# A change to a kernel

A Trainium2 kernel in raw Bass. Each change is traced through the code before it is run; then its result is given, and at the end why.

## The inputs

From the reference program:

~~~python
kernel_name = 'mk_rec_standalone_d1_rec_r8_705aee'
_drawn_inputs = setup_inputs
def setup_inputs(seed: int=0):
    np.random.seed(seed)
    _w = jnp.asarray
    def _rec_inputs():
        import jax
        import jax.numpy as jnp
        _rk = jax.random.key(seed)
        r_input = jax.random.randint(jax.random.fold_in(_rk, 1), (512, 200), 23, 149997, jnp.int32)
        return r_input
    r_input = _rec_inputs()
    def _L0_rec_setup():
        import jax, jax.numpy as jnp
        import numpy as np
        NTOKEN = 18750
        NINP = 64
        NHID = 2 * NINP
        NEDGE = 300000
        B, L = (64, 200)
        def gcn_conv(x, W, b, src, dst, n):
            h = x @ W
            deg = jnp.zeros((n,), h.dtype).at[dst].add(1.0) + 1.0
            dinv = jax.lax.rsqrt(deg)
            norm = dinv[src] * dinv[dst]
            agg = jax.ops.segment_sum(h[src] * norm[:, None], dst, num_segments=n)
            return agg + h * (dinv * dinv)[:, None] + b
        key = jax.random.key(seed)
        ks = jax.random.split(key, 8)
        def xavier(k, shape):
            scale = (2.0 / (shape[0] + shape[1])) ** 0.5
            return scale * jax.random.normal(k, shape, jnp.float32)
        emb = xavier(ks[0], (NTOKEN, NINP)).at[0].set(0.0)
        W1 = xavier(ks[1], (NINP, NHID))
        b1 = jnp.zeros((NHID,), jnp.float32)
        W2 = xavier(ks[2], (NHID, NINP))
        b2 = jnp.zeros((NINP,), jnp.float32)
        edge_index = jax.random.randint(ks[3], (2, NEDGE), 0, NTOKEN, dtype=jnp.int32).astype(jnp.int64)
        inp = jax.random.randint(ks[4], (B, L), 0, NTOKEN, dtype=jnp.int32).astype(jnp.int64)
        input_timestamp = jax.random.randint(ks[5], (B, L), 0, 37500, dtype=jnp.int32).astype(jnp.int64)
        return {'emb': emb, 'W1': W1, 'b1': b1, 'W2': W2, 'b2': b2, 'input': inp, 'input_timestamp': input_timestamp, 'edge_index': edge_index}
    _L0_rec_all = _L0_rec_setup()
    _L0_rec_in = {k: v for k, v in _L0_rec_all.items() if k in ('emb', 'W1', 'b1', 'W2', 'b2', 'input_timestamp', 'edge_index')}
    del _L0_rec_all
    return {'r_input': r_input, 'L0_rec_emb': _L0_rec_in['emb'], 'L0_rec_W1': _L0_rec_in['W1'], 'L0_rec_b1': _L0_rec_in['b1'], 'L0_rec_W2': _L0_rec_in['W2'], 'L0_rec_b2': _L0_rec_in['b2'], 'L0_rec_input_timestamp': _L0_rec_in['input_timestamp'], 'L0_rec_edge_index': _L0_rec_in['edge_index']}
def setup_inputs(seed=0):
    import zlib
    import numpy as np
    out = dict(_drawn_inputs(seed))
    spreads = {'L0_rec_b1': (0.0, 0.1), 'L0_rec_b2': (0.0, 0.1)}
    factors = {'L0_rec_emb': 8.0, 'L0_rec_W1': 8.0}
    for name, (base, spread) in spreads.items():
        noise = np.random.default_rng([zlib.crc32(name.encode()), seed]).standard_normal(out[name].shape)
        drawn = base * np.exp(spread * noise) if base else spread * noise
        out[name] = jnp.asarray(drawn.astype(out[name].dtype))
    for name, factor in factors.items():
        out[name] = (out[name] * factor).astype(out[name].dtype)
    return out
~~~

## The kernel

This version passes the check below. Parts that the changes do not touch are left out, as marked.

~~~python
from contextlib import ExitStack
import concourse.bass as bass
from concourse import mybir
ALU = mybir.AluOpType
ACT = mybir.ActivationFunctionType
AX = mybir.AxisListType
F32 = mybir.dt.float32
BF16 = mybir.dt.bfloat16
I32 = mybir.dt.int32
I16 = mybir.dt.int16
P = 128
NODES, F, HID, EDGES = 18750, 64, 128, 300000
# ... lines 13 to 15 left out
LAST = NODES - 1
# ... lines 17 to 19 left out
RCOLS = -(-RT // ROUND) * ROUND
FILL = 25
BLOCKS = -(-NODES // P)
BB = 8
NBATCH = 19
PADB = BB * NBATCH
FULLB = NODES // P
TAIL = NODES - FULLB * P
PARTS = 3
ROW = PARTS * F
ARENA = 260 * ROW
CHUNKS, SB = 5, 16
COLS = (1 << SB) // P
ALL = CHUNKS * COLS
# ... lines 34 to 41 left out
HH = 8
TT = 4
HALVES = EC // HH
HU = 6
SUP, SPE, ST = 4, 24, 68
ZB0 = SPE * SUP
ZB = BLOCKS - ZB0
ZT, ZLAST = 18, 10
# ... lines 50 to 53 left out
TQ = -(-PT // P)
BT = 4
FBS = BLOCKS - SUP + 1
FBMAX = (FBS * FBS - 1) * ((1 << 15) + 1)
SBT = ST // BT
NB = SPE * SBT
NPAIR = NB // 2
# ... lines 61 to 63 left out
def gcn_program(nc, r_input, emb, w1, b1, w2, b2, edges, out):
# ... lines 65 to 71 stand in the diff
        def sb(name, shape, dt):
            return ctx.enter_context(nc.sbuf_tensor(name, shape, dt))
        def sem(name):
            return ctx.enter_context(nc.semaphore(name))
        arena = sb("arena", [P, ARENA], BF16)
        xtab = arena[:, 0:PADB * ROW]
        xtab4 = xtab.rearrange("p (b a f) -> p b a f", a=PARTS, f=F)
        acc = arena[:, PADB * ROW:PADB * ROW + 2 * PADB * F].bitcast(F32)
        acc3 = acc.rearrange("p (b f) -> p b f", f=F)
# ... lines 81 to 90 left out
        rel = temp[:, ALL + 2 * TQ * P:ALL + 2 * TQ * P + TQ * P // 2].bitcast(I16)
# ... lines 92 to 107 left out
        grow = steps_oh[:, :, 0:BT * ROW]
        dwin = oh[:, :, :].rearrange("p h e -> p (h e)")[:, 0:2 * BT * SUP * P].rearrange("p (s t e) -> p s t e", s=2, t=BT)
# ... lines 110 to 115 stand in the diff
        sidx = sb("sidx", [P, DT], I32)
        free = res[:, :, :].rearrange("p n f -> p (n f)")
# ... lines 118 to 127 left out
        ends_i = sb("ends_i", [P, TQ], I32)
        ends_h = sb("ends_h", [P, TQ], BF16)
        ends_f = sb("ends_f", [P, TQ], F32)
# ... lines 131 to 138 stand in the diff
        diff = sb("diff", [P, P], F32)
        stepsum = sb("stepsum", [P, PADB], F32)
        colf = sb("colf", [P, P], F32)
        rowf = sb("rowf", [P, 1], F32)
        ident = sb("ident", [P, P], F32)
# ... lines 144 to 149 stand in the diff
        w1t = sb("w1t", [HID, P], F32)
# ... lines 151 to 153 left out
        b2r = sb("b2r", [P, F], F32)
        w12 = sb("w12", [P, P], F32)
        c12 = sb("c12", [P, F], F32)
# ... lines 157 to 170 left out
        lrow = sb("lrow", [P, F], F32)
        fill = zring[:, :, :].rearrange("p u f -> p (u f)")[:, 0:2 * FILL * F].bitcast(F32)
# ... lines 173 to 179 left out
        psum = [ctx.enter_context(nc.psum_tensor(f"ps{i}", [P, 512], F32)) for i in range(8)]
        pg = psum[0:2]
        py = [psum[2:4], psum[4:6]]
        pz = psum[6:8]
        emb_in = sem("emb_in")
# ... lines 185 to 197 left out
        root = sem("root")
# ... lines 199 to 205 stand in the diff
        turned = sem("turned")
        ev_dve = sem("ev_dve")
        ev_act = sem("ev_act")
        key_out = sem("key_out")
        sources_ready = sem("sources_ready")
        rel_ready = sem("rel_ready")
        rel_out = sem("rel_out")
        ends_ready = sem("ends_ready")
        bc = sem("bc")
        sorted_ready = sem("sorted_ready")
        srow_in = [sem(f"srow_in{s}") for s in range(2)]
        s_ready = sem("s_ready")
        gmm = sem("gmm")
        evac = sem("evac")
        d_ready = sem("d_ready")
        ymm = sem("ymm")
        y_evac = sem("y_evac")
        gathered = [sem(f"gathered{u}") for u in range(ZT)]
        zmm = sem("zmm")
        z_evac = sem("z_evac")
# ... lines 226 to 233 left out
        x_mm = sem("x_mm")
# ... lines 235 to 252 stand in the diff
        out_idx = sem("out_idx")
# ... lines 254 to 256 left out
        block = ctx.enter_context(nc.Block())
# ... lines 258 to 264 stand in the diff
        for k in range(1, SB + 1):
# ... lines 266 to 300 left out
        final, spare = cur, other
        SORT_STEPS = done
# ... lines 303 to 306 left out
        EV = [(sum(t[2] for t, d in zip(turns[:n], BY_DVE) if d), sum(t[2] for t, d in zip(turns[:n], BY_DVE) if not d))
              for n in range(len(turns) + 1)]
# ... lines 309 to 314 stand in the diff
            return x.rearrange("p (b f) -> p b f", f=F)
# ... lines 316 to 324 left out
        def _(sp):
            for n, side in ((1, dst_raw), (0, src_raw)):
                sp.dma_start(side[:, 0:EFULL], edges[n][0:EFULL * P].rearrange("(p j) -> p j", p=P)).then_inc(edge_in, 16)
            sp.dma_start(w1s[:, :], w1).then_inc(w_in, 16)
            sp.dma_start(w2s[:, :], w2).then_inc(w_in, 16)
            sp.dma_start(b1s[:, :], b1.rearrange("(h a) -> h a", a=1)).then_inc(w_in, 16)
            sp.dma_start(b2r[:, :], b2.rearrange("(a f) -> a f", a=1).to_broadcast([P, F])).then_inc(w_in, 16)
            sp.dma_start(req[:, :], r_input.rearrange("a b -> (a b)").rearrange("(p t) -> p t", p=P)).then_inc(req_in, 16)
            sp.wait_ge(const, 1)
            for n, side in ((1, dst_raw), (0, src_raw)):
                sp.dma_start(side[0:EREST, EFULL:EFULL + 1],
# ... lines 336 to 368 stand in the diff
            sp.wait_ge(filled, 16)
        @block.gpsimd
        def _(pool):
# ... lines 372 to 377 left out
            for k in range(SB):
# ... lines 379 to 384 left out
                pool.iota(dst, pattern=[d for d in pattern if d[1] > 1], base=0, channel_multiplier=0,
# ... lines 386 to 411 stand in the diff
                    many = pool.value_load(flag[0:1, 0:1], min_val=0, max_val=1)
                with pool.If(many >= 1):
                    pool.wait_ge(x_begin, layer + 1)
                    pool.dma_start(k_a, saved).then_inc(x_keys, 16)
                    with pool.Fori(0, ALL) as t:
# ... lines 417 to 431 stand in the diff
                for q in range(QG):
# ... lines 433 to 438 left out
                for q in range(QG):
                    with pool.If(most > r * ROUND + q * OG):
                        pool.wait_ge(got[q], (r + 1) * (16 * OG))
                        pool.sem_inc(held, 1)
# ... lines 443 to 447 left out
                for q in range(QG):
                    with pool.If(most > r * ROUND + q * OG):
                        pool.wait_ge(put[q], (r + 1) * (16 * OG))
                        pool.sem_inc(held, 1)
                pool.sem_inc(round_done, 1)
        @block.scalar
        def _(act):
            act.wait_ge(nlo_ready, 1)
            act.activation(first_sign[:, :], nlo[:, 0:1], ACT.Sign)
            with act.Fori(0, HALVES // HU) as i:
                for s in range(HU // 3):
# ... lines 459 to 461 left out
                                                   bias=nlo[:, bass.ds(i * (HU * HH) + ((3 * s + 2) * HH + t), 1)])
# ... lines 463 to 482 stand in the diff
                    if what != "from_l":
                        for c in range(turns[n_turn][2]):
                            to = dst[:, c * COLS:(c + 1) * COLS]
                            if k == SB + 1 and c == 4:
                                to = k_e[:, :]
                            if k == SB + 3 and c:
                                to = turns[n_turn][1][:, c * COLS:(c + 1) * COLS]
# ... lines 490 to 514 stand in the diff
                act.wait_ge(picked, 1)
# ... lines 516 to 518 left out
        def _(pe):
            visits = Count(pe, "pe_visits")
            pe.sem_inc(hist_mm, HFREE)
            pe.sem_inc(ymm, FREE)
            pe.sem_inc(zmm, ZT)
            pe.wait_ge(const, 2)
            pe.wait_ge(w_in, 64)
            pe.transpose(psum[6][:, 0:F], w1s[:, :], ident[0:F, 0:F]).then_inc(setup_mm, 1)
# ... lines 527 to 529 left out
            def count_half(bank, h, n, steps=None):
                blk = oh[:, h, P * HH:(P + BLOCKS) * HH].rearrange("p (s j t) -> p s j t", s=HH // TT, t=TT)
# ... lines 532 to 537 left out
                mm.then_inc(hist_mm, 1)
            def count_end(bank):
                pe.matmul(bank[:, 0:BLOCKS], ones[:, :], zero[:, :], start=False, stop=True).then_inc(counted, 1)
# ... lines 541 to 555 left out
            pe.wait_ge(deg_steps, 1)
# ... lines 557 to 562 stand in the diff
                    pe.wait_ge(ev_dve, EV[n][0])
                if EV[n][1]:
                    pe.wait_ge(ev_act, EV[n][1])
                for c in range(units):
                    for q in range(COLS // P):
                        mm = pe.transpose(psum[c][:, q * P:(q + 1) * P],
                                          src[:, c * COLS + q * P:c * COLS + (q + 1) * P], ident[:, :])
                    mm.then_inc(turned, 1)
# ... lines 571 to 576 stand in the diff
                for q in range(4 * c, min(4 * c + 4, TQ)):
                    mm = pe.transpose(psum[c][:, (q - 4 * c) * P:(q - 4 * c + 1) * P], final[:, q * P:(q + 1) * P], ident[:, :])
                mm.then_inc(turned, 1)
            pe.wait_ge(ends_ready, 1)
            for c in range(4):
                for q in range(4 * c, min(4 * c + 4, TQ)):
                    mm = pe.matmul(psum[4 + c][:, (q - 4 * c) * P:(q - 4 * c + 1) * P], ends_h[:, q:q + 1].to_broadcast([P, P]),
                                   ident_h[:, :], start=True, stop=True)
                mm.then_inc(bc, 1)
            pe.wait_ge(ends_ready, 2)
            pe.matmul(psum[0][:, 0:1], ones[:, :], bad_h[:, :], start=True, stop=True).then_inc(bc, 1)
            pe.wait_ge(sorted_ready, 1)
# ... lines 589 to 595 stand in the diff
                        fbp[0:1, j:j + 2], engines=[pe.engine], min_val=0, max_val=FBMAX,
                        skip_runtime_bounds_check_because="every field holds a clamped block number")[1]
                def gather(j, t, k):
# ... lines 599 to 602 left out
                    mm = pe.matmul(pg[t // 2][:, t % 2 * ROW:(t % 2 + 1) * ROW], s_oh[:, j // 2 % 2, k, e:e + P],
                                   arena[:, bass.ds(fb * ROW + k * ROW, ROW)], start=(k == 0), stop=(k == SUP - 1))
                    if t % 2 and k == SUP - 1:
                        mm.then_inc(gmm, 1)
# ... lines 607 to 610 left out
                def z_tiles(j):
                    for n in z_range(j):
                        blk, u = n // ZT, n % ZT
# ... lines 614 to 631 left out
                for j in range(NB):
# ... lines 633 to 638 left out
                    for t in range(BT):
                        if t % 2 == 0:
                            pe.wait_ge(evac, 2 * layer * NB + 2 * j + t // 2 + 1 + FREE)
# ... lines 642 to 645 left out
                with pe.If(many >= 1):
                    with pe.Fori(0, ALL) as t:
                        pe.wait_ge(x_idx, t + (layer * ALL + 1))
                        pe.transpose(psum[7][0:1, 0:P], xdsf[:, 0:1], ident[:, :]).then_inc(x_tr, 1)
                        pe.wait_ge(x_ends, t + (layer * ALL + 1))
                        pe.sem_inc(held, 1)
                        s = pe.value_load(xspan[0:1, 0:1], min_val=0, max_val=PADB - 1)
                        pe.wait_ge(x_got[layer], t * 16 + 16)
                        pe.sem_inc(held, 1)
                        with pe.Fori(0, s + 1) as j:
                            visits.add()
                            pe.wait_ge(x_oh, visits.value())
                            for a in range(PARTS):
                                mm = pe.matmul(psum[6][:, 0:F], xoh, zring[:, 0, a * F:(a + 1) * F],
                                               start=(a == 0), stop=(a == PARTS - 1))
# ... lines 661 to 687 stand in the diff
            chain = Count(dve, "dve_chain")
            blk_reg = dve.alloc_register("dve_block")
            at = [0]
# ... lines 691 to 693 left out
            def link(ins):
                at[0] += 1
                ins.then_inc(step, 1)
                dve.wait_ge(step, at[0])
            def one_hots(lane_of, block_of, half, h, n):
                dve.wait_ge(hist_mm, n)
                both = ((oh[:, h, 0:P * HH], lane_of, P), (oh[:, h, P * HH:(P + BLOCKS) * HH], block_of, BLOCKS))
                for o, d, m in both[0 if lane_of is not None else 1:]:
                    dve.tensor_tensor(o.rearrange("p (s j t) -> p s j t", s=HH // TT, t=TT),
                                      iorep[:, 0:m, :].unsqueeze(1).to_broadcast([P, HH // TT, m, TT]),
                                      d[:, bass.ds(half * HH, HH)].rearrange("p (s t) -> p s t", t=TT).unsqueeze(2)
                                      .to_broadcast([P, HH // TT, m, TT]), ALU.is_equal).then_inc(hist_oh, 1)
            dve.sem_inc(s_ready, FREE)
# ... lines 707 to 813 left out
            link(dve.tensor_tensor(nwt[:, :], dinv[:, :], dinv[:, :], ALU.mult))
            link(dve.tensor_tensor(nwt[:, :], nwt[:, :], deg[:, :], ALU.mult))
            link(dve.tensor_scalar(nwt[:, :], nwt[:, :], -0.5, 1.5, ALU.mult, ALU.add))
# ... lines 817 to 824 stand in the diff
                if n == 0:
# ... lines 826 to 834 left out
                elif n == 2:
# ... lines 836 to 839 left out
                    dve.sem_inc(counts_in, 1)
# ... lines 841 to 928 left out
            dve.wait_ge(step, at[0])
# ... lines 930 to 935 left out
            dve.sem_inc(sorted_ready, 1)
            more = dve.value_load(nmore_i[0:1, 0:1], min_val=1, max_val=MORE)
            with dve.Fori(0, more) as r:
# ... lines 939 to 944 left out
                chain.add()
# ... lines 946 to 967 stand in the diff
                    for k in range(SUP):
                        made = dve.tensor_scalar(s_oh[:, p % 2, k, :], srow[:, p % 2, :], lanes[:, k:k + 1], None, ALU.is_equal)
                    made.then_inc(s_ready, 1)
                def y_out(sl):
# ... lines 972 to 975 left out
                    done.then_inc(y_evac, 1)
                def z_out(blk):
                    dve.tensor_reduce(acc[:, (ZB0 + blk) * F:(ZB0 + blk + 1) * F],
                                      pz[blk % 2][:, 0:ROW].rearrange("p (a f) -> p f a", f=F), AX.X, ALU.add).then_inc(z_evac, 1)
                def taken_out(j0, j1):
                    for sl in range(SPE):
                        if j0 <= (sl + 1) * SBT - 1 < j1:
                            y_out(sl)
# ... lines 984 to 989 stand in the diff
                    taken_out(j - 2, j - 1)
                    for n in z_range(j):
                        dve.tensor_scalar(zoh[:, n % ZT, :], io_h[:, 0:P], dl[:, PT + n:PT + n + 1], None, ALU.is_equal)
                    for t in range(BT):
# ... lines 994 to 999 stand in the diff
                        cb = comp[:, 0:RCOLS].bitcast(I32)
                        rtmp = keys[:, 0:2 * RCOLS]
                        t0, t1 = rtmp[:, 0:RCOLS], rtmp[:, RCOLS:2 * RCOLS]
# ... lines 1003 to 1005 left out
                        link(dve.tensor_scalar(t0, comp[:, 0:RCOLS], 0.0, float(1 << 20), ALU.is_equal, ALU.mult))
                        link(dve.tensor_tensor(ccol[:, 1, :], t0, t1, ALU.add))
# ... lines 1008 to 1015 stand in the diff
                        ins.then_inc(x_chain, 1)
                        dve.wait_ge(x_chain, chain.value())
                    made_x = [layer * 12 * CHUNKS]
                    def prepared(ins):
# ... lines 1020 to 1032 stand in the diff
                        prepared(dve.tensor_scalar(t3, t0, float(SUP * P), float(-SUP * P), ALU.mult, ALU.add))
                        prepared(dve.tensor_tensor(t0.bitcast(F32), t2, t3, ALU.add))
# ... lines 1035 to 1041 left out
                    dve.sem_inc(held, 1)
                    with dve.Fori(0, ALL) as t:
                        then(dve.tensor_copy(xsrc[:, :], k_a[:, bass.ds(t, 1)].bitcast(I32)))
                        then(dve.tensor_copy(xdsf[:, :], k_b[:, bass.ds(t, 1)]))
                        dve.sem_inc(x_idx, 1)
                        dve.wait_ge(x_tr, t + (layer * ALL + 1))
                        dve.sem_inc(held, 1)
# ... lines 1049 to 1053 left out
                        dve.sem_inc(x_ends, 1)
                        dve.sem_inc(held, 1)
                        first = dve.value_load(xends_i[0:1, 0:1], min_val=0, max_val=PADB - 1)
                        s = dve.value_load(xspan[0:1, 0:1], min_val=0, max_val=PADB - 1)
                        with dve.Fori(0, s + 1) as j:
# ... lines 1059 to 1063 left out
                            dve.wait_ge(x_mm, visits.value())
# ... lines 1065 to 1088 stand in the diff
    import concourse.bacc as bacc
# ... lines 1090 to 1100 left out
~~~

## The check

Each version is built for the chip and then run in the instruction-level simulator with its race detector on. The run must end, and the outputs must be finite and agree with the reference within bounds. A version can fail by a data race, a semaphore race, a deadlock, NaN or inf, wrong values, a read of memory that it has not written, or a refusal by the build. The simulator fills memory that was never written with NaN and refuses most reads of bytes that still belong to an earlier tile.

## Change 1, to the kernel above

~~~diff
--- before.py
+++ after.py
@@ -65,7 +65,7 @@
     table = nc.dram_tensor("table", (PADB * P, ROW), BF16, kind="Internal").ap()
     srel = nc.dram_tensor("srel", (1, TQ * P * P), I16, kind="Internal").ap()
     saved = nc.dram_tensor("saved", (P, ALL), F32, kind="Internal").ap()
-    last = nc.dram_tensor("last", (1, F), F32, kind="Internal").ap()
+    table1 = nc.dram_tensor("table1", (PADB * P, ROW), BF16, kind="Internal").ap()
     nodes = nc.dram_tensor("nodes", (NODES, F), F32, kind="Internal").ap()
     ctx = ExitStack()
     with ctx:
@@ -110,6 +110,7 @@
         zring = sb("zring", [P, ZT, ROW], BF16)
         zoh = sb("zoh", [P, ZT, P], BF16)
         res = sb("res", [P, 2, BB * F], F32)
+        zt = res
         io_h = sb("io_h", [P, SUP * P], I16)
         lanes = sb("lanes", [P, SUP], F32)
         dl = sb("dl", [P, ALL], F32)
@@ -131,8 +132,7 @@
         fbp = sb("fbp", [1, TQ * P // BT], I32)
         fbq = sb("fbq", [1, TQ * P // BT], I32)
         half = sgn_l[:, :, :].rearrange("p n j -> p (n j)").bitcast(F32)
-        stage, zt = (half[:, n * 2 * BB * F:(n + 1) * 2 * BB * F].rearrange("p (n f) -> p n f", n=2) for n in range(2))
-        tnode = arena[:, PADB * ROW + 2 * PADB * F:PADB * ROW + 2 * PADB * F + 2 * BB * F].bitcast(F32)
+        xpart = half[:, 0:SUP * ROW].bitcast(BF16).rearrange("p (n k a f) -> p n k a f", n=2, k=SUP, a=PARTS)
         dinv = sb("dinv", [P, PADB], F32)
         deg = sb("deg", [P, PADB], F32)
         nwt = sb("nwt", [P, PADB], F32)
@@ -144,6 +144,7 @@
         ident_h = sb("ident_h", [P, P], BF16)
         ones = sb("ones", [P, P], BF16)
         onesf = sb("onesf", [P, P], F32)
+        minus_h = onesf[:, 0:P // 2].bitcast(BF16)
         zero = sb("zero", [P, BLOCKS], BF16)
         first_sign = sb("first_sign", [P, 1], F32)
         w1s = sb("w1s", [F, HID], F32)
@@ -199,7 +200,6 @@
         scaled = sem("scaled")
         hi_done = sem("hi_done")
         mid_done = sem("mid_done")
-        res_done = sem("res_done")
         lo_done = sem("lo_done")
         tab_out = sem("tab_out")
         k_stage = sem("k_stage")
@@ -235,18 +235,27 @@
         x_chain = sem("x_chain")
         held = sem("held")
         setup_mm = sem("setup_mm")
-        node_st = sem("node_st")
         node_tr = sem("node_tr")
         node_zt = sem("node_zt")
         node_mm = sem("node_mm")
         node_x = sem("node_x")
-        rows_ready = sem("rows_ready")
+        rest_mm = sem("rest_mm")
+        unit_sum = sem("unit_sum")
+        unit_x = sem("unit_x")
+        unit_hi = sem("unit_hi")
+        unit_res = sem("unit_res")
+        unit_mid = sem("unit_mid")
+        unit_lo = sem("unit_lo")
+        tab1_out = sem("tab1_out")
+        tab_in = sem("tab_in")
+        x_sums = sem("x_sums")
+        x_out = sem("x_out")
+        redone = sem("redone")
         nodes_out = sem("nodes_out")
         counts = sem("counts")
         picked = sem("picked")
         counts_in = sem("counts_in")
         count_tr = sem("count_tr")
-        last_out = sem("last_out")
         last_in = sem("last_in")
         fill_ready = sem("fill_ready")
         filled = sem("filled")
@@ -258,7 +267,8 @@
         OH_STEP = 2 * HU - HU // 3
         HFREE = 8
         FREE = 2
-        PIECES = [(0, 37), (37, 74), (74, 110), (110, FULLB)]
+        PIECES = [(0, 37), (37, 74), (74, 110), (110, BLOCKS)]
+        AFTER = [-1] * 6 + [1, 3, 5, 7, 8, 9, 10, 11, 12, 13, 14, 15, 16]
         steps = [("sign", 0, k_b, k_a, 0, ALL)]
         turns = []
         done, cur, other = 1, k_a, k_b
@@ -309,6 +319,15 @@
         def z_range(j):
             return range(DT * j // NB, DT * (j + 1) // NB)
         Z_LAST = [[j for j in range(NB) if min(blk * ZT + ZT, DT) - 1 in z_range(j)][0] for blk in range(ZB)]
+        UNITS = [(sl * SUP, SUP, (sl + 1) * SBT + 1) for sl in range(SPE)]
+        UNITS += [(ZB0 + n, min(2, ZB - n), Z_LAST[min(n + 1, ZB - 1)] + 2) for n in range(0, ZB, 2)]
+        UNITS = sorted(UNITS, key=lambda unit: unit[2])
+        NU = len(UNITS)
+        UNITS = [(b, n, min(at, NB)) for b, n, at in UNITS]
+        NODES_OUT = sum((b < FULLB) + (b + n > FULLB) for b, n, _ in UNITS)
+        LAG = 9
+        def units_at(j):
+            return [(u, b, n) for u, (b, n, at) in enumerate(UNITS) if at == j]
         def z_used(layer, u):
             return layer * (DT // ZT + (1 if u < DT % ZT else 0))
         def b3(x):
@@ -336,33 +355,54 @@
                              edges[n][EFULL * P:EDGES].rearrange("(p a) -> p a", a=1)).then_inc(edge_in, 16)
             sp.dma_start(acc3[:, 0:FULLB, :], emb[0:FULLB * P, :].rearrange("(b p) f -> p b f", p=P)).then_inc(emb_in, 16)
             sp.dma_start(acc3[0:TAIL, FULLB, :], emb[FULLB * P:NODES, :]).then_inc(emb_in, 16)
+            for g in range(NBATCH):
+                sp.wait_ge(lo_done, g + 1)
+                sp.dma_start(table[g * BB * P:(g + 1) * BB * P, :].rearrange("(b p) f -> p b f", p=P),
+                             xtab[:, g * BB * ROW:(g + 1) * BB * ROW].rearrange("p (b f) -> p b f", f=ROW)).then_inc(tab_out, 16)
+            sp.wait_ge(k_stage, SORT_STEPS)
+            sp.dma_start(saved, final).then_inc(key_out, 16)
+            sp.wait_ge(rel_ready, 1)
+            sp.dma_start(srel.rearrange("a (q r e) -> r (a q) e", r=P, e=P),
+                         rel.rearrange("p (q e) -> p q e", e=P)).then_inc(rel_out, 16)
+            sp.wait_ge(key_out, 16)
+            sp.wait_ge(rel_out, 16)
+            sp.wait_ge(sorted_ready, 1)
+            def unit_out(layer, u, b, n):
+                if layer == 0:
+                    sp.wait_ge(unit_lo, u + 1)
+                    sp.dma_start(table1[b * P:(b + n) * P, :].rearrange("(b p) f -> p b f", p=P),
+                                 xpart[:, u % 2, 0:n, :, :].rearrange("p b a f -> p b (a f)")).then_inc(tab1_out, 16)
+                else:
+                    sp.wait_ge(unit_x, NU + u + 1)
+                    whole = min(n, FULLB - b)
+                    if whole:
+                        sp.dma_start(nodes[b * P:(b + whole) * P, :].rearrange("(b p) f -> p b f", p=P),
+                                     acc3[:, b:b + whole, :]).then_inc(nodes_out, 16)
+                    if whole < n:
+                        sp.dma_start(nodes[FULLB * P:NODES, :], acc3[0:TAIL, FULLB, :]).then_inc(nodes_out, 16)
             for layer in range(2):
-                for g in range(NBATCH):
-                    sp.wait_ge(lo_done, layer * NBATCH + g + 1)
-                    sp.dma_start(table[g * BB * P:(g + 1) * BB * P, :].rearrange("(b p) f -> p b f", p=P),
-                                 xtab[:, g * BB * ROW:(g + 1) * BB * ROW].rearrange("p (b f) -> p b f", f=ROW)).then_inc(tab_out, 16)
-                if layer == 0:
-                    sp.wait_ge(k_stage, SORT_STEPS)
-                    sp.dma_start(saved, final).then_inc(key_out, 16)
-                    sp.wait_ge(rel_ready, 1)
-                    sp.dma_start(srel.rearrange("a (q r e) -> r (a q) e", r=P, e=P),
-                                 rel.rearrange("p (q e) -> p q e", e=P)).then_inc(rel_out, 16)
-                    sp.wait_ge(key_out, 16)
-                    sp.wait_ge(rel_out, 16)
-                    sp.wait_ge(sorted_ready, 1)
+                lag = LAG if layer == 0 else 4
                 for p in range(NPAIR):
+                    for j in (2 * p - 7, 2 * p - 6):
+                        for unit in units_at(j - lag):
+                            unit_out(layer, *unit)
                     sp.wait_ge(s_ready, layer * NPAIR + p + FREE - 1)
                     sp.dma_start(srow[:, p % 2, :],
                                  srel[0:1, p * 2 * BT * P:(p + 1) * 2 * BT * P].to_broadcast([P, 2 * BT * P])
                                  ).then_inc(srow_in[p % 2], 16)
-            sp.wait_ge(rows_ready, 1)
-            sp.dma_start(last, acc3[(LAST % P):(LAST % P) + 1, LAST // P, :]).then_inc(last_out, 16)
-            sp.wait_ge(last_out, 16)
-            sp.dma_start(lrow[:, :], last.to_broadcast([P, F])).then_inc(last_in, 16)
-            for n, (blk0, blk1) in enumerate(PIECES):
-                sp.wait_ge(rows_ready, n + 2)
-                sp.dma_start(nodes[blk0 * P:blk1 * P, :].rearrange("(b p) f -> p b f", p=P), acc3[:, blk0:blk1, :]).then_inc(nodes_out, 16)
-            sp.dma_start(nodes[FULLB * P:NODES, :], acc3[0:TAIL, FULLB, :]).then_inc(nodes_out, 16)
+                for j in range(2 * NPAIR - 7, NB + lag + 1):
+                    for unit in units_at(j - lag):
+                        unit_out(layer, *unit)
+                if layer == 0:
+                    sp.wait_ge(tab1_out, 16 * NU)
+                    sp.wait_ge(ymm, NB + FREE)
+                    sp.wait_ge(redone, 1)
+                    for lo, up in PIECES:
+                        sp.dma_start(xtab[:, lo * ROW:up * ROW].rearrange("p (b f) -> p b f", f=ROW),
+                                     table1[lo * P:up * P, :].rearrange("(b p) f -> p b f", p=P)).then_inc(tab_in, 16)
+            sp.wait_ge(nodes_out, 16 * NODES_OUT)
+            sp.wait_ge(redone, 2)
+            sp.dma_start(lrow[:, :], nodes[LAST:LAST + 1, :].to_broadcast([P, F])).then_inc(last_in, 16)
             rows = out.rearrange("a b f -> (a b) f").rearrange("(p r t) f -> p r (t f)", p=P, t=FILL)
             sp.wait_ge(fill_ready, 1)
             sp.dma_start(rows, fill.unsqueeze(1).to_broadcast([P, RT // FILL, FILL * F])).then_inc(filled, 16)
@@ -386,26 +426,17 @@
                           allow_small_or_imprecise_dtypes=True).then_inc(iotas, 1)
             many = None
             for layer in range(2):
-                for g in range(NBATCH):
-                    b = layer * NBATCH + g
-                    x, xt = acc3[:, g * BB:(g + 1) * BB, :], xtab4[:, g * BB:(g + 1) * BB, :, :]
-                    pool.wait_ge(hi_done, b + 1)
-                    if b >= 2:
-                        pool.wait_ge(mid_done, b - 1)
-                        pool.wait_ge(lo_done, b - 1)
-                    pool.tensor_tensor(b3(res[:, b % 2, :]), x, xt[:, :, 0, :], ALU.subtract).then_inc(res_done, 1)
-                    if layer == 0:
-                        pool.wait_ge(res_done, b + 1)
-                        pool.wait_ge(mid_done, b + 1)
-                        pool.tensor_tensor(xt[:, :, 2, :], b3(res[:, b % 2, :]), xt[:, :, 1, :], ALU.subtract).then_inc(lo_done, 1)
-                pool.wait_ge(tab_out, 16 * NBATCH * (layer + 1))
+                rows_of = (table, table1)[layer]
                 if layer == 0:
+                    pool.wait_ge(tab_out, 16 * NBATCH)
                     pool.wait_ge(sources_ready, 1)
+                else:
+                    pool.wait_ge(tab1_out, 16 * NU)
                 for n in range(DT):
                     u = n % ZT
                     pool.wait_ge(zmm, layer * DT + n + 1)
                     pool.indirect_dma_start(
-                        out=zring[:, u, :], out_offset=None, in_=table,
+                        out=zring[:, u, :], out_offset=None, in_=rows_of,
                         in_offset=bass.IndirectOffsetOnAxis(ap=sidx[:, n:n + 1], axis=0)).then_inc(gathered[u], 16)
                 if layer == 0:
                     pool.wait_ge(sorted_ready, 1)
@@ -417,15 +448,28 @@
                         pool.wait_ge(x_idx, t + (layer * ALL + 1))
                         pool.sem_inc(held, 1)
                         pool.indirect_dma_start(
-                            out=zring[:, 0, :], out_offset=None, in_=table,
+                            out=zring[:, 0, :], out_offset=None, in_=rows_of,
                             in_offset=bass.IndirectOffsetOnAxis(ap=xsrc[:, 0:1], axis=0)).then_inc(x_got[layer], 16)
+                    pool.wait_ge(x_sums, layer + 1)
+                    if layer == 0:
+                        pool.wait_ge(tab1_out, 16 * NU)
+                        for lo, up in PIECES:
+                            pool.dma_start(table1[lo * P:up * P, :].rearrange("(b p) f -> p b f", p=P),
+                                           xtab[:, lo * ROW:up * ROW].rearrange("p (b f) -> p b f", f=ROW)).then_inc(x_out, 16)
+                        pool.wait_ge(x_out, 64)
+                    else:
+                        pool.wait_ge(nodes_out, 16 * NODES_OUT)
+                        pool.dma_start(nodes[0:FULLB * P, :].rearrange("(b p) f -> p b f", p=P), acc3[:, 0:FULLB, :]).then_inc(x_out, 16)
+                        pool.dma_start(nodes[FULLB * P:NODES, :], acc3[0:TAIL, FULLB, :]).then_inc(x_out, 16)
+                        pool.wait_ge(x_out, 96)
                     pool.nop()
+                pool.sem_inc(redone, 1)
             result = out.rearrange("a b f -> (a b) f")
             pool.wait_ge(counts, 1)
             most = pool.value_load(nreq[0:1, 0:1], min_val=0, max_val=RT)
             rounds = pool.value_load(nreq[0:1, 1:2], min_val=1, max_val=RCOLS // ROUND)
             pool.sem_inc(round_done, 1)
-            pool.wait_ge(nodes_out, 16 * (len(PIECES) + 1))
+            pool.wait_ge(nodes_out, 16 * NODES_OUT)
             with pool.Fori(0, rounds) as r:
                 pool.wait_ge(out_idx, r + 1)
                 pool.sem_inc(held, 1)
@@ -463,20 +507,27 @@
                     last_step.then_inc(hist_steps, 1)
             act.wait_ge(deg_ready, 1)
             act.activation(nwt[:, :], deg[:, :], ACT.Sqrt).then_inc(root, 1)
-            def high(b):
-                g = b % NBATCH
-                if b < NBATCH:
-                    act.wait_ge(scaled, 1)
-                else:
-                    act.wait_ge(node_x, g + 1)
-                act.activation(xtab4[:, g * BB:(g + 1) * BB, 0, :], acc3[:, g * BB:(g + 1) * BB, :], ACT.Copy).then_inc(hi_done, 1)
-            def middle(b):
-                g = b % NBATCH
-                act.wait_ge(res_done, b + 1)
-                act.activation(xtab4[:, g * BB:(g + 1) * BB, 1, :], b3(res[:, b % 2, :]), ACT.Copy).then_inc(mid_done, 1)
-            for g in range(NBATCH):
-                high(g)
-                middle(g)
+            def weigh(g):
+                blocks = range(g * BB, (g + 1) * BB)
+                parts = xtab4[:, g * BB:(g + 1) * BB, :, :]
+                act.wait_ge(node_tr, g + 1)
+                act.activation(zt[:, g % 2, :], psum[5][:, :], ACT.Copy).then_inc(node_zt, 1)
+                act.wait_ge(node_mm, g + 1)
+                for q, blk in enumerate(blocks):
+                    made = act.activation(acc3[:, blk, :], psum[6][:, q * F:(q + 1) * F], ACT.Copy, scale=dinv[:, blk:blk + 1])
+                made.then_inc(node_x, 1)
+                act.wait_ge(node_x, g + 1)
+                act.activation(parts[:, :, 0, :], acc3[:, g * BB:(g + 1) * BB, :], ACT.Copy).then_inc(hi_done, 1)
+                act.wait_ge(rest_mm, 2 * g + 1)
+                act.activation(parts[:, :, 1, :], b3(psum[5][:, :]), ACT.Copy).then_inc(mid_done, 1)
+                act.wait_ge(rest_mm, 2 * g + 2)
+                act.activation(parts[:, :, 2, :], b3(psum[6][:, :]), ACT.Copy).then_inc(lo_done, 1)
+            def weigh_after(n):
+                for g in range(NBATCH):
+                    if AFTER[g] == n:
+                        weigh(g)
+            act.wait_ge(scaled, 1)
+            weigh_after(-1)
             n_turn = 0
             for what, k, src, dst, before, wide in steps:
                 if what in ("from_l", "from_t", "units"):
@@ -490,25 +541,25 @@
                             act.wait_ge(turned, TURNED[n_turn] + c + 1)
                             sign = float(SIGNS[k][c]) if what == "units" else 1.0
                             act.activation(to, psum[c][:, 0:COLS], ACT.Copy, scale=sign).then_inc(ev_act, 1)
+                    weigh_after(n_turn)
                     n_turn += 1
             for layer in range(2):
-                for j in range(NB):
-                    act.wait_ge(ymm, layer * NB + j - 1 + FREE)
-                    for h in range(2):
-                        act.wait_ge(gmm, 2 * layer * NB + 2 * j + h + 1)
-                        act.activation(grow[:, j % 2, h * 2 * ROW:(h + 1) * 2 * ROW], pg[h][:, 0:2 * ROW],
-                                       ACT.Copy).then_inc(evac, 1)
-                if layer == 0:
-                    for g in range(NBATCH + 2):
-                        if g < NBATCH:
-                            act.wait_ge(node_tr, g + 1)
-                            if g >= 2:
-                                act.wait_ge(node_mm, g - 1)
-                            act.activation(zt[:, g % 2, :], psum[g % 2][:, :], ACT.Copy).then_inc(node_zt, 1)
-                        if 1 <= g < NBATCH + 1:
-                            high(NBATCH + g - 1)
-                        if g >= 2:
-                            middle(NBATCH + g - 2)
+                for j in range(NB + LAG):
+                    if j < NB:
+                        act.wait_ge(ymm, layer * NB + j - 1 + FREE)
+                        for h in range(2):
+                            act.wait_ge(gmm, 2 * layer * NB + 2 * j + h + 1)
+                            act.activation(grow[:, j % 2, h * 2 * ROW:(h + 1) * 2 * ROW], pg[h][:, 0:2 * ROW],
+                                           ACT.Copy).then_inc(evac, 1)
+                    if layer == 0:
+                        for u, b, n in units_at(j - 3):
+                            act.wait_ge(unit_x, u + 1)
+                            if u >= 2:
+                                act.wait_ge(tab1_out, 16 * (u - 1))
+                            act.activation(xpart[:, u % 2, 0:n, 0, :], acc3[:, b:b + n, :], ACT.Copy).then_inc(unit_hi, 1)
+                        for u, b, n in units_at(j - 5):
+                            act.wait_ge(unit_res, u + 1)
+                            act.activation(xpart[:, u % 2, 0:n, 1, :], b3(res[:, u % 2, 0:n * F]), ACT.Copy).then_inc(unit_mid, 1)
             act.wait_ge(counts, 1)
             rounds = act.value_load(nreq[0:1, 1:2], min_val=1, max_val=RCOLS // ROUND)
             with act.Fori(0, rounds) as r:
@@ -557,6 +608,32 @@
             pe.matmul(psum[4][:, 0:BLOCKS], diff[:, :], stepsum[:, 0:BLOCKS], start=True, stop=True).then_inc(setup_mm, 1)
             pe.wait_ge(deg_ready, 1)
             pe.matmul(psum[6][:, 0:BLOCKS], onesf[:, :], deg[:, 0:BLOCKS], start=True, stop=True).then_inc(setup_mm, 1)
+            def weigh(g):
+                x = acc[:, g * BB * F:(g + 1) * BB * F]
+                parts = xtab4[:, g * BB:(g + 1) * BB, :, :]
+                if g:
+                    pe.wait_ge(lo_done, g)
+                for q in range(BB // 2):
+                    mm = pe.transpose(psum[5][:, q * P:(q + 1) * P], x[:, q * P:(q + 1) * P], ident[:, :])
+                mm.then_inc(node_tr, 1)
+                pe.wait_ge(node_zt, g + 1)
+                for q in range(BB // 2):
+                    mm = pe.matmul(psum[6][:, q * P:(q + 1) * P], zt[:, g % 2, q * P:(q + 1) * P], w12[:, :], start=True, stop=True)
+                mm.then_inc(node_mm, 1)
+                pe.wait_ge(hi_done, g + 1)
+                pe.matmul(psum[5][:, :], ident[:, :], x, start=True, stop=False)
+                pe.matmul(b3(psum[5][:, :]), minus_h, parts[:, :, 0, :], start=False, stop=True).then_inc(rest_mm, 1)
+                pe.wait_ge(mid_done, g + 1)
+                pe.matmul(psum[6][:, :], ident[:, :], x, start=True, stop=False)
+                pe.matmul(b3(psum[6][:, :]), minus_h, parts[:, :, 0, :], start=False, stop=False)
+                pe.matmul(b3(psum[6][:, :]), minus_h, parts[:, :, 1, :], start=False, stop=True).then_inc(rest_mm, 1)
+            def weigh_after(n):
+                for g in range(NBATCH):
+                    if AFTER[g] == n:
+                        weigh(g)
+            pe.wait_ge(emb_in, 32)
+            pe.wait_ge(scaled, 1)
+            weigh_after(-1)
             for n, (ready, src, units) in enumerate(turns):
                 pe.wait_ge(k_stage, ready)
                 if EV[n][0]:
@@ -571,6 +648,7 @@
                 if n == RND0 + 1:
                     pe.wait_ge(counts_in, 1)
                     pe.transpose(psum[7][0:1, 2 * P:3 * P], cnt[:, 0:1], ident[:, :]).then_inc(count_tr, 1)
+                weigh_after(n)
             pe.wait_ge(k_stage, SORT_STEPS)
             pe.wait_ge(ev_act, EV[-1][1])
             for c in range(4):
@@ -589,7 +667,7 @@
             many = pe.value_load(flag[0:1, 0:1], min_val=0, max_val=1)
             for layer in range(2):
                 if layer:
-                    pe.wait_ge(lo_done, 2 * NBATCH)
+                    pe.wait_ge(tab_in, 16 * len(PIECES))
                 packed = [None, None]
                 def windows(j):
                     packed[0:2] = nc.values_load_multi_w_load_instructions(
@@ -661,27 +739,6 @@
                             mm.then_inc(x_mm, 1)
                         pe.nop()
                     pe.nop()
-                if layer == 0:
-                    def rows_t(g):
-                        pe.wait_ge(node_st, g + 1)
-                        if g >= 2:
-                            pe.wait_ge(node_zt, g - 1)
-                        for q in range(BB // 2):
-                            mm = pe.transpose(psum[g % 2][:, q * P:(q + 1) * P], stage[:, g % 2, q * P:(q + 1) * P], ident[:, :])
-                        mm.then_inc(node_tr, 1)
-                    def rows_mm(g):
-                        pe.wait_ge(node_zt, g + 1)
-                        if g >= 2:
-                            pe.wait_ge(node_x, g - 1)
-                        for q in range(BB // 2):
-                            mm = pe.matmul(psum[2 + g % 2][:, q * P:(q + 1) * P], zt[:, g % 2, q * P:(q + 1) * P], w12[:, :],
-                                           start=True, stop=True)
-                        mm.then_inc(node_mm, 1)
-                    rows_t(0)
-                    for g in range(NBATCH):
-                        if g + 1 < NBATCH:
-                            rows_t(g + 1)
-                        rows_mm(g)
         @block.vector
         def _(dve):
             visits = Count(dve, "dve_visits")
@@ -817,8 +874,7 @@
             link(dve.tensor_tensor(dinv[:, :], dinv[:, :], nwt[:, :], ALU.mult))
             note(dve.memset(dinv[:, BLOCKS:PADB], 0.0))
             link(dve.tensor_scalar(dinv[:, FULLB:BLOCKS], rowf[:, :], float(TAIL), dinv[:, FULLB:BLOCKS], ALU.is_lt, ALU.mult))
-            dve.wait_ge(emb_in, 32)
-            link(dve.tensor_tensor(acc3, acc3, dinv[:, :].unsqueeze(2).to_broadcast([P, PADB, F]), ALU.mult))
+            link(dve.tensor_scalar(minus_h, ident[:, :], -1.0, None, ALU.mult))
             dve.sem_inc(scaled, 1)
             def requests(n):
                 t0, t1 = (ccol[:, q, 0:RT] for q in range(2))
@@ -946,22 +1002,6 @@
                 dve.tensor_copy(comp[:, bass.ds(r * 8 + DONE8, 8)], top8[:, :]).then_inc(x_chain, 1)
                 dve.wait_ge(x_chain, chain.value())
             many = dve.value_load(flag[0:1, 0:1], min_val=0, max_val=1)
-            def node_stage(g):
-                d3 = dinv[:, g * BB:(g + 1) * BB].unsqueeze(2).to_broadcast([P, BB, F])
-                if g >= 2:
-                    dve.wait_ge(node_tr, g - 1)
-                dve.tensor_tensor(b3(stage[:, g % 2, :]), acc3[:, g * BB:(g + 1) * BB, :], d3, ALU.mult).then_inc(node_st, 1)
-            def node_next(g):
-                d3 = dinv[:, g * BB:(g + 1) * BB].unsqueeze(2).to_broadcast([P, BB, F])
-                dve.wait_ge(node_mm, g + 1)
-                if g:
-                    dve.wait_ge(node_x, g)
-                link(dve.tensor_tensor(b3(tnode[:, :]), b3(psum[2 + g % 2][:, :]), c12[:, :].unsqueeze(1).to_broadcast([P, BB, F]), ALU.add))
-                dve.tensor_tensor(acc3[:, g * BB:(g + 1) * BB, :], b3(tnode[:, :]), d3, ALU.mult).then_inc(node_x, 1)
-            def node_low(g):
-                xt = xtab4[:, g * BB:(g + 1) * BB, :, :]
-                dve.wait_ge(mid_done, NBATCH + g + 1)
-                dve.tensor_tensor(xt[:, :, 2, :], b3(res[:, (NBATCH + g) % 2, :]), xt[:, :, 1, :], ALU.subtract).then_inc(lo_done, 1)
             for layer in range(2):
                 def s_build(p):
                     dve.wait_ge(srow_in[p % 2], 16 * (layer * NPAIR // 2 + p // 2 + 1))
@@ -984,6 +1024,36 @@
                     for blk in range(ZB):
                         if j0 <= Z_LAST[blk] < j1:
                             z_out(blk)
+                def units_step(j):
+                    for u, b, n in units_at(j - 1):
+                        sums = sum(sl * SUP <= b for sl in range(SPE)) if b < ZB0 else 0
+                        if sums:
+                            dve.wait_ge(y_evac, layer * SPE + sums + FREE)
+                        else:
+                            dve.wait_ge(z_evac, layer * ZB + b + n - ZB0 + FREE)
+                        add = c12 if layer == 0 else b2r
+                        for blk in range(b, b + n):
+                            made = dve.scalar_tensor_tensor(out=acc3[:, blk, :], in0=acc3[:, blk, :], scalar=dinv[:, blk:blk + 1],
+                                                            in1=add[:, :], op0=ALU.mult, op1=ALU.add)
+                        made.then_inc(unit_x if layer else unit_sum, 1)
+                    if layer:
+                        return
+                    for u, b, n in units_at(j - 2):
+                        dve.wait_ge(unit_sum, u + 1)
+                        dve.tensor_tensor(acc3[:, b:b + n, :], acc3[:, b:b + n, :],
+                                          dinv[:, b:b + n].unsqueeze(2).to_broadcast([P, n, F]), ALU.mult).then_inc(unit_x, 1)
+                    for u, b, n in units_at(j - 4):
+                        dve.wait_ge(unit_hi, u + 1)
+                        if u >= 2:
+                            dve.wait_ge(unit_mid, u - 1)
+                            dve.wait_ge(unit_lo, u - 1)
+                        dve.tensor_tensor(b3(res[:, u % 2, 0:n * F]), acc3[:, b:b + n, :], xpart[:, u % 2, 0:n, 0, :],
+                                          ALU.subtract).then_inc(unit_res, 1)
+                    for u, b, n in units_at(j - 6):
+                        dve.wait_ge(unit_mid, u + 1)
+                        dve.wait_ge(unit_res, u + 1)
+                        dve.tensor_tensor(xpart[:, u % 2, 0:n, 2, :], b3(res[:, u % 2, 0:n * F]), xpart[:, u % 2, 0:n, 1, :],
+                                          ALU.subtract).then_inc(unit_lo, 1)
                 s_build(0)
                 for j in range(NB):
                     dve.wait_ge(ymm, layer * NB + j - 1 + FREE)
@@ -994,6 +1064,7 @@
                         made = dve.tensor_scalar(dwin[:, j % 2, t, :], io_h[:, :], dl[:, j * BT + t:j * BT + t + 1],
                                                  None, ALU.is_equal)
                     made.then_inc(d_ready, 1)
+                    units_step(j)
                     if j % 2 == 0 and j // 2 + 1 < NPAIR:
                         s_build(j // 2 + 1)
                     if layer and j == NB - 1:
@@ -1008,8 +1079,8 @@
                         dve.sem_inc(picked, 1)
                 dve.wait_ge(ymm, (layer + 1) * NB + FREE)
                 taken_out(NB - 2, NB)
-                dve.wait_ge(y_evac, (layer + 1) * SPE + FREE)
-                dve.wait_ge(z_evac, (layer + 1) * ZB + FREE)
+                for j in range(NB, NB + LAG):
+                    units_step(j)
                 with dve.If(many >= 1):
                     def then(ins):
                         chain.add()
@@ -1020,13 +1091,19 @@
                         made_x[0] += 1
                         ins.then_inc(x_prep, 1)
                         dve.wait_ge(x_prep, made_x[0])
+                    if layer == 0:
+                        dve.wait_ge(tab1_out, 16 * NU)
+                    else:
+                        dve.wait_ge(nodes_out, 16 * NODES_OUT)
+                    then(dve.tensor_tensor(acc3, xtab4[:, :, 0, :], xtab4[:, :, 1, :], ALU.add))
+                    then(dve.tensor_tensor(acc3, acc3, xtab4[:, :, 2, :], ALU.add))
                     dve.sem_inc(x_begin, 1)
                     dve.wait_ge(x_keys, 16 * (layer + 1))
                     dve.sem_inc(held, 1)
                     for c in range(CHUNKS):
                         key = k_a[:, c * COLS:(c + 1) * COLS].bitcast(I32)
                         to = k_b[:, c * COLS:(c + 1) * COLS]
-                        t0, t1, t2, t3 = (x[:, q, :].bitcast(I32) for x in (stage, zt) for q in range(2))
+                        t0, t1, t2, t3 = (half[:, q * COLS:(q + 1) * COLS].bitcast(I32) for q in range(4))
                         prepared(dve.tensor_scalar(t0, key, 24, None, ALU.logical_shift_right))
                         prepared(dve.tensor_scalar(t1.bitcast(F32), t0, float(HIGH), None, ALU.is_lt))
                         prepared(dve.tensor_scalar(t2, key, SUP * P - 1, None, ALU.bitwise_and))
@@ -1065,24 +1142,20 @@
                             rows_of = acc[:, bass.ds(at_blk * F, F)]
                             then(dve.tensor_tensor(rows_of, psum[6][:, 0:F], rows_of, ALU.add))
                         dve.nop()
+                    by_root = dinv[:, :].unsqueeze(2).to_broadcast([P, PADB, F])
+                    then(dve.tensor_tensor(acc3, acc3, by_root, ALU.mult))
+                    then(dve.tensor_tensor(acc3, acc3, (b2r if layer else c12)[:, :].unsqueeze(1).to_broadcast([P, PADB, F]), ALU.add))
+                    if layer == 0:
+                        then(dve.tensor_tensor(acc3, acc3, by_root, ALU.mult))
+                        for a in range(PARTS):
+                            then(dve.tensor_copy(xtab4[:, :, a, :], acc3))
+                            if a < PARTS - 1:
+                                then(dve.tensor_tensor(acc3, acc3, xtab4[:, :, a, :], ALU.subtract))
+                    dve.sem_inc(x_sums, 1)
                     dve.nop()
-                if layer == 0:
-                    for g in range(NBATCH + 3):
-                        if g < NBATCH:
-                            node_stage(g)
-                        if 1 <= g < NBATCH + 1:
-                            node_next(g - 1)
-                        if g >= 3:
-                            node_low(g - 3)
-            for n, (blk0, blk1) in enumerate([(FULLB, BLOCKS)] + PIECES):
-                m = blk1 - blk0
-                if n == 1:
-                    dve.wait_ge(last_in, 16)
-                    link(dve.tensor_copy(fill.rearrange("p (t f) -> p t f", f=F), lrow[:, :].unsqueeze(1).to_broadcast([P, FILL, F])))
-                    dve.sem_inc(fill_ready, 1)
-                link(dve.tensor_tensor(acc3[:, blk0:blk1, :], acc3[:, blk0:blk1, :], dinv[:, blk0:blk1].unsqueeze(2).to_broadcast([P, m, F]), ALU.mult))
-                link(dve.tensor_tensor(acc3[:, blk0:blk1, :], acc3[:, blk0:blk1, :], b2r[:, :].unsqueeze(1).to_broadcast([P, m, F]), ALU.add))
-                dve.sem_inc(rows_ready, 1)
+            dve.wait_ge(last_in, 16)
+            link(dve.tensor_copy(fill.rearrange("p (t f) -> p t f", f=F), lrow[:, :].unsqueeze(1).to_broadcast([P, FILL, F])))
+            dve.sem_inc(fill_ready, 1)
 _INS = ["r_input", "L0_rec_emb", "L0_rec_W1", "L0_rec_b1", "L0_rec_W2", "L0_rec_b2", "L0_rec_edge_index"]
 def kernel(**inputs):
     import numpy as np
~~~

### Trace

1. Hunks in order.
- DRAM: `last` goes, `table1` (152·128 rows of 192 bf16) comes.
- SBUF names: `zt = res`; `xpart` in `half[:, 0:768]`; `stage` and `tnode` go; `minus_h` over `onesf[:, 0:64]`.
- Semaphores: `res_done`, `node_st`, `rows_ready`, `last_out` go; `rest_mm`, `unit_*`, `tab1_out`, `tab_in`, `x_sums`, `x_out`, `redone` come.
- Constants: `PIECES` ends at `BLOCKS`; `AFTER`, `UNITS`, `NODES_OUT`, `LAG`.
- SP: `unit_out` per unit, `tab_in` reload, `lrow` read from `nodes`.
- Pool: residuals removed; layer 1 gathers from `table1`; fallback stores.
- ACT and PE: `weigh(g)` on psum[5] and psum[6] among the sort turns; ACT makes unit parts 0 and 1.
- DVE: `minus_h` write; `units_step`; fallback rebuild of `acc3`; final scaling removed.

2. Algebra. Before, a layer summed `emb*dinv`, then applied `w12`, `c12` and `dinv`. Now `weigh` stores `dinv*(emb@w12)` first, and `units_step` does `acc*dinv + c12`, then `*dinv`. The sum over edges is linear, so `w12` commutes with it. Layer 1 does `acc*dinv + b2r`, as the removed tail did. Rows past TAIL=62 in block 146 keep `dinv`=0, so they end at 0. Equal.

3. Shapes. `xpart`: 768 f32 are 1536 bf16 = 2·4·3·64. The t0..t3 views take 4·512 = 2048 f32 of `half`, the extent `stage` and `zt` had. `minus_h`: 64 f32 give 128 bf16, written from `ident` before `scaled`; PE waits on `scaled` before its first use. Its earlier reader, the `onesf` matmul, signals `setup_mm`; the DVE wait for it is in lines left out.

4. `weigh` by hand. `AFTER` has 6+4+9 = 19 entries, equal to NBATCH. At g=0: transposes fill psum[5], ACT copies to `zt` slot 0 (`node_zt` 1), PE fills psum[6], ACT writes `acc3` (`node_x`), then part 0 (`hi_done` 1). PE waits on `hi_done` before reusing psum[5], by which time ACT's psum[5] and psum[6] reads have finished. Part 1 comes from psum[5] after `rest_mm` 1; PE overwrites psum[6] only after `mid_done` 1, when the `node_x` read is long over; part 2 after `rest_mm` 2. At g=1, PE waits on `lo_done` 1. At g=18 the values are `rest_mm` 37 and 38. Sort turns use psum[0..4] and the count transpose psum[7], so nothing shown meets these banks during a turn. The later `bc` matmuls on psum[6] follow `pe.wait_ge(ev_act, EV[-1][1])`; whether a turn follows number 16 is in lines left out.

5. Unit list. SBT=17, NB=408. Slice units have `at` 18, 35, 52, up to 409 clamped to 408. DT = 50·18+10 = 910 from ZT and ZLAST, about 2.23 tiles per step. Unit z0 ends on tile 35, in step 16, so `at`=18; z1 ends on tile 71, step 32, `at`=34. The sorted order starts u0 (18), u1 (18), u2 (34), u3 (35). Count: 24+26 = 50. Stores to `nodes`: 49 units begin below block 146, and block 146 gives the tail store, so NODES_OUT = 50, equal to the DMAs issued.

6. Deadlock? On ACT, hi of u needs the store of u−2, which needs mid of u−2 from the same ACT queue. That blocks if `at` of u exceeds that of u−2 by at most 2. Start: 34−18 = 16. End: z48/49 ends on tile 899, step 403, `at`=405, followed by 408 and 408; hi of the last is at j=411, mid of the 405 unit at 410. DVE's lo is then at 411, and SP has issued all its `srow` loads by then. SP's final loop reaches 417 = 408+9, DVE and ACT reach 416, enough for 408+6. No cycle.

7. `xpart` has two slots, `u % 2`. Who frees a slot? ACT: `if u >= 2: act.wait_ge(tab1_out, 16 * (u - 1))`, then it writes `xpart[:, u % 2, 0:n, 0, :]`. Every store uses the one semaphore: `.then_inc(tab1_out, 16)`. At u=2 the wait is for 16, meant as "store of u0 done", since u0 used slot 0.

8. Can another increment supply that 16? SP waits for `unit_lo` 1, issues u0's store, waits for `unit_lo` 2, issues u1's store. Between them SP has no wait on `tab1_out`. Is u1's store held back by anything that follows u0's completion? u1's hi on ACT has no `tab1_out` wait (u<2); its residual waits only on `unit_hi`; its mid on `unit_res`; its lo on `unit_mid` and `unit_res`. So no. Both `at` are 18, so both lo instructions run in DVE step 24, and the two stores go out back to back. ACT's hi for u2 is at j=37, with both stores issued.

9. Are two stores on the SP queue ordered in completion? The Trainium skill's DMA page states that completion is not FIFO per issuing engine, that a transfer's engines add their +1 independently, and that when two DMAs in flight share one semaphore a wait for the first can pass on the second's increments; it asks for one semaphore per in-flight slot. So, taken by itself, `tab1_out >= 16` can be met by a mixture of u0's and u1's increments while u0's store still reads slot 0. ACT would then overwrite those bytes.

10. Middle trip: u=20 waits for 304 = 16·19 with u0..u19 possibly issued, 320 in all; hi of u20 was preceded on ACT only by a wait for 288 on `tab1_out`. The last, u=49, waits for 768 with 784 possible. Each wait except the total ones is of this kind. By contrast `srow_in` has one semaphore per slot, `gathered` one per ring entry.

11. Of the remaining waits on DMA counts, `tab1_out` 16·NU, `tab_in` 64, `nodes_out` 800, `x_out` 64 then 96, `last_in` 16 are totals of everything issued so far, so no substitution occurs in these. The `xtab` reload waits on `ymm` NB+FREE, so PE's layer-0 reads are over, and on `redone`.

12. Layer-1 writes of `acc` by DVE follow its own `unit_hi` waits, so ACT's reads are over. Gathers of `table1` wait for all 50 stores; whether any padding row above block 146 is indexed depends on lines left out.

13. Weighing. The values, counts and queue orders close. The shared `tab1_out` with partial thresholds does not: it holds on every schedule as an unordered pair of increments against one wait, first at u=2. Time slack of about 13 steps makes wrong data unlikely, but a detector works on order rather than time. The forecast is a semaphore race, with the unordered rewrite of `xpart` as the data side of the same fault.

Verdict before the run: it fails with a semaphore race (chance of passing: 15 in 100).

### Result

The version was refused by the build.

~~~text
ValueError: DMA of tensor nodes needs 18688 descriptors, 1169 per DMA engine including its semaphore entry when spread over all 16 engines; the Pool's descriptor ring holds 1022 data descriptors plus one semaphore entry per engine, so at most 16352 data descriptors in all. One descriptor moves the last dimension of the access pattern, a run of 64 element(s) of 4 bytes, and the other dimensions repeat it 18688 times in total (access pattern [[64, 128], [8192, 146], [1, 64]]). Split this dma_start into several smaller ones (along the last dimension for a long row, along the first for many rows).
  line 1171, in kernel: gcn_program(nc, *args, out)
  line 410, in gcn_program: @block.gpsimd
  line 462, in _: pool.dma_start(nodes[0:FULLB * P, :].rearrange("(b p) f -> p b f", p=P), acc3[:, 0:FULLB, :]).then_inc(x_out, 16)
~~~

## Trying a fix

The message names line 462, the layer-1 fallback store that the change added on the Pool queue: `nodes[0:FULLB * P, :]` from `acc3`. Its pattern is 128 partitions by 146 blocks by a run of 64 fp32, so 128 * 146 = 18688 descriptors. Over 16 engines that is 1168, plus one semaphore entry, 1169. The Pool ring takes 1022 data descriptors per engine, 16352 in all. The fallback needs a store of at most 127 blocks per DMA. The layer-0 fallback just above already splits by `PIECES`, at most 37 * 128 = 4736 descriptors, so the same ranges serve here, the last clipped from `BLOCKS` to `FULLB`. The `x_out` total must follow: 64 from layer 0, then 5 * 16, which is 144 instead of 96. No other printed Pool store exceeds the limit.

~~~diff
--- before.py
+++ after.py
@@ -460,7 +460,9 @@
                     else:
                         pool.wait_ge(nodes_out, 16 * NODES_OUT)
-                        pool.dma_start(nodes[0:FULLB * P, :].rearrange("(b p) f -> p b f", p=P), acc3[:, 0:FULLB, :]).then_inc(x_out, 16)
+                        for lo, up in PIECES:
+                            up = min(up, FULLB)
+                            pool.dma_start(nodes[lo * P:up * P, :].rearrange("(b p) f -> p b f", p=P), acc3[:, lo:up, :]).then_inc(x_out, 16)
                         pool.dma_start(nodes[FULLB * P:NODES, :], acc3[0:TAIL, FULLB, :]).then_inc(x_out, 16)
-                        pool.wait_ge(x_out, 96)
+                        pool.wait_ge(x_out, 16 * (2 * len(PIECES) + 1))
                     pool.nop()
                 pool.sem_inc(redone, 1)
~~~

The four stores need 4736, 4736, 4736 - 128 * 1 = 4608 and 4608 descriptors, under 16352, and still cover blocks 0 to 145; the fifth store holds the tail. The new total 144 equals everything issued on `x_out`. The refusal should go. It came before any simulation, so the partial `tab1_out` waits of steps 7 to 10 remain untested, and a semaphore race there is the likely next result. Chance of passing: 20 in 100.

The patched version failed with a semaphore race.

~~~text
SemaphoreRace: SP (I-612) increments semaphore 183:tab1_out from 752 to 768 and is not ordered after Activation (I-12565)'s wait for it >= 752, which can be met by SP (I-610) (incremented it to 752) and also by this update: on hardware the wait may pass after either.
~~~

### A second try, on top of the first

The run shows the refusal gone; a fault it hid now shows, the one that steps 7 to 10 of the trace found. In the message, SP I-610 raises `tab1_out` to 752, the 47th store, u=46; I-612 raises it to 768, u=47. The ACT wait for 752 is `16 * (u - 1)` at u=48, meant to free slot 0 of `xpart`. Store 47 is issued after `unit_lo` alone, so it is ordered after neither that wait nor the increments it counts. The repair can supply either order. Making SP wait for `16 * u` before store u orders every later increment after the counted ones, and mends every `u >= 2` at once while the total waits stay as they are. A semaphore per slot would also do but changes every total wait. Other printed DMA counts are totals or per slot.

~~~diff
--- before.py
+++ after.py
@@ -371,4 +371,6 @@
                 if layer == 0:
                     sp.wait_ge(unit_lo, u + 1)
+                    if u:
+                        sp.wait_ge(tab1_out, 16 * u)
                     sp.dma_start(table1[b * P:(b + n) * P, :].rearrange("(b p) f -> p b f", p=P),
                                  xpart[:, u % 2, 0:n, :, :].rearrange("p b a f -> p b (a f)")).then_inc(tab1_out, 16)
~~~

Before store u all u earlier stores have completed, so at most one increment of 16 is open and a wait for `16 * (u - 1)` really means that store u-2 is done. SP waits only on its own issued DMAs, so no cycle arises; `srow` loads may start a little later. The remaining risk is a third fault behind this one, in the value comparison or in left-out lines. Chance of passing: 77 in 100.

The patched version passed the check.

The run confirms that both edits build together and that the check passes on the paths this input takes, in the simulator and not on a chip; the side of the `many >= 1` branch that it does not take was not tested. The wait cures the race but adds more order than needed: two layer-0 unit stores can no longer overlap. "Other printed DMA counts are totals or per slot" is false: `x_got[layer]` is awaited at `t * 16 + 16`, safe because the next `x_idx` follows `x_mm`.

## Why change 1 failed

The first rule is that a DMA issued from Pool has to fit its descriptor ring. The limit comes from the build's message; the Trainium skill's hang-debugging page names the hazard. The branch is built whether or not it is taken. Before the change SP stored `nodes`, in PIECES, so the Pool ring was not involved.

The second rule decides the race: for a wait for at least a count, an increment that it did not count but that could stand in for a counted one is safe when ordered after the wait or after the increments that it counted, and here, at u=48, it was ordered after neither. Data of two DMAs in flight lands in no fixed order between engines. Before the change there was no `xpart` ring, and the stores of `xtab` were awaited on `tab_out` as a total per layer.

On a chip. The build refuses this version, so no program exists and nothing reaches a chip.

The trace in hindsight. Step 11 is true as far as it goes, but it stops short. It lists "`x_out` 64 then 96" and checks only the semaphore totals; no step counted the descriptors of the new Pool DMAs. It assumed that a DMA whose count adds up can also be built. The printed code pointed at it: the layer-0 fallback splits its store `for lo, up in PIECES`, while layer 1 sends `acc3[:, 0:FULLB, :]` at once.

Step 13 and the verdict forecast a semaphore race and did not consider a build limit. A refusal by the build comes first, so the forecast missed the first result. The race of steps 7 to 10 was real all the same: the second run reported it once the version could be built, though at u=48 and not at u=2, where step 13 placed it first. That run names one pair, at u=48, and the detector reported none of the earlier ones. In the patched version SP waits for the earlier stores before each new one.

Step 10 is false for its last case, u=49, and in "Each wait except the total ones is of this kind". Units 48 and 49 share `at` 408, so ACT waits for 768 in the hi of u=49 at j=411, before it makes the mid of u=48 at j=413. Store 48 needs that mid through `unit_lo`, so its increment to 784 is ordered after the wait and is safe. The same holds at u=3, where `at` 34 and 35 put the hi of u=3 at j=38 before the mid of u=2 at j=39. The counts of 50 units and `NODES_OUT` 50 recount correctly. Step 2's claim that the rows past TAIL end at 0 holds for layer 0 only: in layer 1 `acc*dinv + b2r` leaves `b2r` there, which does no harm because the tail store takes `acc3[0:TAIL, FULLB, :]`.

To carry over. When a change adds or moves a DMA to the Pool queue, count the contiguous runs that its descriptors move, here 128 partitions times 146 blocks. Divide them over the engines it uses and hold the result against the ring's 1022 data descriptors per engine. Do this also for branches that may never be taken. A refusal by the build does not clear a race that the trace has found: mend that as well.
